# Cross-attention block with layer norms, residuals and a GELU feed-forward

A Trainium2 kernel in raw Bass, and a series of changes to it. Each change is traced through the code, then its result is given.

The kernel walks sixteen chunks of 512 rows; a slot runs the attention half of chunk c beside the feed-forward half of chunk c - 1, and `PLAN` or `PLAN_FIRST` gives each attention step a position among the groups. SP loads tiles, transposes probabilities and stores results; Pool computes `rstd`, the key and value blocks and the additions of `bv`, `bo` and `b2`; Scalar does the activations and most of the high halves; Vector does statistics, maxima and most of the low halves. The TensorE program multiplies fp16 high/low pairs with `triple` into PSUM. Many buffers share words, such as `qT` and `phl` in `qT_words`. Ordering between engines comes from counting semaphores; in the slots most targets are computed from the chunk number.

## The inputs

The reference program's inputs, by name, type and shape:

~~~text
x: float32 [8, 1024, 512]
ctx_1024: float32 [8, 64, 512]
L0_xattn_wq: float32 [512, 512]
L0_xattn_wk: float32 [512, 512]
L0_xattn_wv: float32 [512, 512]
L0_xattn_bq: float32 [512]
L0_xattn_bk: float32 [512]
L0_xattn_bv: float32 [512]
L0_xattn_wo: float32 [512, 512]
L0_xattn_bo: float32 [512]
L0_xattn_ln1_g: float32 [512]
L0_xattn_ln1_b: float32 [512]
L0_xattn_ln2_g: float32 [512]
L0_xattn_ln2_b: float32 [512]
L0_xattn_w1: float32 [512, 2048]
L0_xattn_b1: float32 [2048]
L0_xattn_w2: float32 [2048, 512]
L0_xattn_b2: float32 [512]
~~~

## The kernel

This version passes the check below. Parts that the changes do not touch are left out, as marked.

~~~python
from contextlib import ExitStack
import numpy as np
import concourse.bass as bass
from concourse import mybir
F32 = mybir.dt.float32
F16 = mybir.dt.float16
BF16 = mybir.dt.bfloat16
I32 = mybir.dt.int32
ALU = mybir.AluOpType
ACT = mybir.ActivationFunctionType
AX_X = mybir.AxisListType.X
AX_XY = mybir.AxisListType.XY
P = 128
D = 512
KT = D // P
HEADS = 16
HD = D // HEADS
GH = P // HD
BATCH = 8
SQ = 1024
SC = 64
NCTX = BATCH * SC
FF = 2048
NJ = FF // P
CHUNK = 512
TT = CHUNK // P
HALF = CHUNK // 2
NCHUNK = BATCH * SQ // CHUNK
NPAIR = HEADS // 2
EPS = 1e-5
MASKED = -(2.0 ** 120)
TINY = 1e-18
LN_SCALE = 2.0 ** 10
PROB_SCALE = 2.0 ** 14
LN_BOUND = D
LAG = 2
GROUPS = NJ + LAG
PLAN = {
    2: [("T", 0)], 4: [("T", 1)], 5: [("T", 2), ("T", 3)],
    6: [("Q", 0)], 7: [("Q", 1)], 8: [("Q", 2)], 9: [("Q", 3)],
    10: [("S", 0)], 12: [("S", 1)], 13: [("S", 2)], 15: [("S", 3)],
    16: [("E", 0), ("E", 1), ("E", 2), ("E", 3)],
    19: [("Z", 0)], 20: [("Z", 1)], 21: [("Z", 2)], 22: [("Z", 3)],
    23: [("V", 0), ("V", 1)], 25: [("V", 2), ("V", 3)],
    26: [("O", 0)], 27: [("O", 1)], 28: [("O", 2)], 29: [("O", 3), ("H", 0)],
    30: [("H", 1)], 31: [("H", 2)], 33: [("H", 3)],
}
PLAN_FIRST = {
    0: [("Q", 0)], 1: [("Q", 1)], 2: [("Q", 2)], 3: [("Q", 3)],
    4: [("S", 0)], 5: [("W", 2)], 6: [("S", 1), ("E", 0)], 7: [("W", 3)],
    8: [("S", 2), ("E", 1)], 9: [("S", 3), ("E", 2)], 10: [("E", 3)],
    12: [("Z", 0)], 13: [("Z", 1)], 14: [("Z", 2)], 15: [("Z", 3)],
    16: [("V", 0), ("V", 1)], 17: [("V", 2), ("V", 3)],
    18: [("O", 0)], 19: [("O", 1)], 20: [("O", 2)], 21: [("O", 3)],
    22: [("H", 0)], 23: [("H", 1)], 24: [("H", 2)], 25: [("H", 3)],
}
W2_SUMS_AT = (0, 1, 20, 21)
BIAS_ROWS_AT, BIAS_COLUMNS_AT = 0, 2
SCALES_AT = 3
CONV_FROM = 12
W2_SCALES_AT = 26
def wait(eng, sem, value):
    if isinstance(value, int) and value <= 0:
        return
    eng.wait_ge(sem, value)
def cross_attention_block(nc, x, context, wq, wk, wv, bq, bk, bv, wo, bo,
# ... lines 67 to 70 left out
    with ExitStack() as ctx:
        def sb(name, shape, dt):
            return ctx.enter_context(nc.sbuf_tensor(name, shape, dt))
        def sem(name):
            return ctx.enter_context(nc.semaphore(name))
        wq_hi, wq_lo = (sb(n, [P, KT, D], F16) for n in ("wq_hi", "wq_lo"))
        wo_hi, wo_lo = (sb(n, [P, KT, D], F16) for n in ("wo_hi", "wo_lo"))
        PIECE = KT * D
# ... lines 79 to 94 left out
        ARENA = 34 * D
        arena = sb("arena", [P, ARENA], F32)
        used = [0]
        def carve(words):
            used[0] += words
            assert used[0] <= ARENA
            return arena[:, used[0] - words:used[0]]
        NG = 4
# ... lines 103 to 117 left out
        hT_b = carve(KT * CHUNK)
        x1 = [v.rearrange("p (t n) -> p t n", t=TT) for v in (x1_a, x1_b)]
        hT = [v.bitcast(F16).rearrange("p (a k n) -> p a k n", a=2, k=KT) for v in (hT_a, hT_b)]
        def raw(at, n):
            return arena[:, at + n * PIECE:at + (n + 1) * PIECE].rearrange("p (k n) -> p k n", k=KT)
        ctx_raw, wk_raw, wv_raw, wq_raw, wo_raw = (raw(raw_at, n) for n in range(5))
        unused = arena[:, gelu_at + PIECE:gelu_at + PIECE + PIECE // 2].bitcast(BF16)
        w2_raw += [raw(raw2_at, n) for n in range(N2 // 2)]
        x_sb = sb("x_sb", [P, TT, D], F32)
        xhat = sb("xhat", [P, 2, D], F32)
        act_T = sb("act_T", [P, 2, KT, CHUNK], F16)
        aT_hi, aT_lo = act_T[:, 0], act_T[:, 1]
        qT_words = sb("qT", [P, 2 * KT * CHUNK], F16)
        qT = qT_words[:, :].rearrange("p (a k n) -> p a k n", a=2, k=KT)
        phl = qT_words[:, :].rearrange("p (t a n) -> p t a n", t=2, a=2)
        qT_hi, qT_lo = qT[:, 0], qT[:, 1]
        kT_sb = sb("kT_sb", [P, 2, KT, NCTX], F16)
        v_sb = sb("v_sb", [P, 2, BATCH, D], F16)
        bo_row = sb("bo_row", [P, D], F32)
        b2_row = sb("b2_row", [P, D], F32)
        ident = sb("ident", [P, P], F32)
        ident_bf = sb("ident_bf", [P, P], BF16)
# ... lines 140 to 143 left out
        NV = 6 * KT + NJ
# ... lines 145 to 154 left out
        ROUNDS = (slice(MC, MQ), slice(MQ, MO), slice(MO, M2), slice(M2, M2 + N2))
# ... lines 156 to 172 left out
        def col(n):
            return scales[:, n:n + 1]
        ff2_ps = ctx.enter_context(nc.psum_tensor("ff2_ps", [P, TT, D], F32))
        ff1_ps = ctx.enter_context(nc.psum_tensor("ff1_ps", [P, 2, CHUNK], F32))
        at_ps = ctx.enter_context(nc.psum_tensor("at_ps", [P, 2, CHUNK], F32))
# ... lines 178 to 208 left out
        out_stored = [sem(f"out_stored{t}") for t in range(TT)]
        ln_mv, ln_ve, ln_rstd, ln_out = (sem(n) for n in ("ln_mv", "ln_ve", "ln_rstd", "ln_out"))
        xb_set = sem("xb_set")
        x1b_set = sem("x1b_set")
        blk_set = sem("blk_set")
        (t_ps, q_ps, s_ps, v_ps, o_ps, h_ps, ff1_done, ff2_done) = (sem(n) for n in (
            "t_ps", "q_ps", "s_ps", "v_ps", "o_ps", "h_ps", "ff1_done", "ff2_done"))
        moves_begun = sem("moves_begun")
        z_moved = [sem(f"z_moved{t}") for t in range(TT)]
        t_hi, t_lo, q_out, q_hi, q_lo, s_max, s_sub, e_set, s_sum, s_rec, p_norm = (sem(n) for n in (
            "t_hi", "t_lo", "q_out", "q_hi", "q_lo", "s_max", "s_sub", "e_set", "s_sum", "s_rec", "p_norm"))
        z_hi, z_lo, v_hi, v_lo, x1_set, h_hi, h_lo, g_full, g_hi, g_lo, out_set = (sem(n) for n in (
            "z_hi", "z_lo", "v_hi", "v_lo", "x1_set", "h_hi", "h_lo", "g_full", "g_hi", "g_lo", "out_set"))
        ctxT_banks = [ff2_ps[:, k, :] for k in range(KT)]
        conversions = []
        def convert_pieces(raw_w, scale_at, hi, lo):
            for k in range(KT):
                conversions.append((raw_w[:, k], scale_at(k), hi[:, k], lo[:, k]))
            return len(conversions)
        CONV_K = convert_pieces(wk_raw, lambda k: col(AK), wk_hi, wk_lo)
        CONV_Q = convert_pieces(wq_raw, lambda k: gs1[:, k:k + 1], wq_hi, wq_lo)
        CONV_O = convert_pieces(wo_raw, lambda k: col(AO), wo_hi, wo_lo)
        conv_w1, conv_w2 = {}, {}
        def convert_w1(n):
            conv_w1[n] = convert_pieces(w1_raw[n], lambda k: gs2[:, k:k + 1], w1_pairs[:, n, 0], w1_pairs[:, n, 1])
        def convert_w2(n):
            conv_w2[n] = convert_pieces(w2_raw[n], lambda k: col(A2), w2_hi[:, n * KT:(n + 1) * KT],
                                        w2_lo[:, n * KT:(n + 1) * KT])
        convert_w1(0)
        CONV_FIRST = len(conversions)
# ... lines 239 to 241 left out
        def conversions_at(c, position):
            if isinstance(c, int) and c == 0:
                n = position - CONV_FROM
                return [CONV_Q + n] if 0 <= n < CONV_FIRST - CONV_Q else []
            if isinstance(c, int) and c == 1:
                if position < 4:
                    n = [position - 1] if position else []
                elif position < 7:
                    n = [2 * position - 5, 2 * position - 4]
                else:
                    n = [position + 2]
                return [CONV_FIRST + k for k in n if CONV_FIRST + k < len(conversions)]
            return []
        def plan(c, position):
            return (PLAN_FIRST if isinstance(c, int) and c == 0 else PLAN).get(position, [])
        def halves(c, t):
            return ff2_ps[:, 0:2, :] if isinstance(c, int) and c == 0 and t % 2 else at_ps[:, :, :]
        def slots(eng, slot, loads=False):
            slot(0, 0, True, False, 0)
            slot(1, 1, True, True, None)
            with eng.Fori(0, BATCH - 1 - loads) as i:
                slot(2 * i + 2, 0, True, True, i + 1)
                slot(2 * i + 3, 1, True, True, None)
            if loads:
                slot(NCHUNK - 2, 0, True, True, BATCH - 1)
                slot(NCHUNK - 1, 1, True, True, None)
            slot(NCHUNK, 0, False, True, None)
        block = ctx.enter_context(nc.Block())
        @block.sync
        def _(sp):
            sp.dma_start(ctx_raw, ctx_rows).then_inc(ctx_loaded, 16)
            sp.dma_start(wk_raw, wk.rearrange("(k p) n -> p k n", p=P)).then_inc(w_loaded[W_K], 16)
            row = 0
            for v in (bq, bk, ln1_g, ln1_b, ln2_g, ln2_b, b1):
                n = v.shape[0] // P
                sp.dma_start(vec_rows[row:row + n, :], v.rearrange("(k p) -> k p", p=P)).then_inc(vecs_loaded, 16)
                row += n
            sp.dma_start(wv_raw, wv.rearrange("(k p) n -> p k n", p=P)).then_inc(w_loaded[W_V], 16)
            sp.dma_start(bv_row, bv.rearrange("(a n) -> a n", a=1).to_broadcast([P, D])).then_inc(bv_loaded, 16)
            sp.dma_start(wq_raw, wq.rearrange("(k p) n -> p k n", p=P)).then_inc(w_loaded[W_Q], 16)
            for t in range(TT):
                sp.dma_start(x_sb[:, t], x_tiles[t]).then_inc(x_loaded[t], 16)
            for v, dst in ((bo, bo_row[:, :]), (b2, b2_row[:, :])):
                sp.dma_start(dst, v.rearrange("(a n) -> a n", a=1).to_broadcast([P, D])).then_inc(rows_loaded, 16)
            sp.dma_start(wo_raw, wo.rearrange("(k p) n -> p k n", p=P)).then_inc(w_loaded[W_O], 16)
            for n in range(N1):
                sp.dma_start(w1_raw[n], w1[:, n * D:(n + 1) * D].rearrange("(k p) n -> p k n", p=P)
                             ).then_inc(w_loaded[W_1 + n], 16)
            def load_w2(n):
                sp.dma_start(w2_raw[n], w2[n * D:(n + 1) * D, :].rearrange("(k p) n -> p k n", p=P)
                             ).then_inc(w_loaded[W_2 + n], 16)
            for n in W2_ORDER[:2]:
                load_w2(n)
            def move_values(n, batches):
                even, odd = slice(batches.start, batches.stop, 2), slice(batches.start + 1, batches.stop, 2)
                sp.wait_ge(kv_out, KT + batches.stop // 2)
                for a in range(2):
                    for half in (slice(0, SC), slice(SC, P)):
                        sp.dma_start(v_sb[half, a, odd, :], v_sb[SC:P, a, even, :]).then_inc(v_moved, 16)
                sp.wait_ge(v_moved, (6 * n + 4) * 16)
                for a in range(2):
                    sp.dma_start(v_sb[SC:P, a, even, :], v_sb[0:SC, a, even, :]).then_inc(v_moved, 16)
            move_values(0, slice(0, 2))
            move_values(1, slice(2, BATCH))
            for n in W2_ORDER[2:]:
                load_w2(n)
            def move_probs(c, t):
                sp.wait_ge(z_lo, 4 * c + t + 1)
                sp.sem_inc(moves_begun, 1)
                sp.dma_start_transpose(pT_blocks[t],
                                       phl[:, t % 2].rearrange("p a n -> p (a n)")).then_inc(z_moved[t], 16)
            def slot(c, par, attn, ff, batch):
                if attn:
                    for t in range(TT):
                        move_probs(c, t)
                if not isinstance(c, int) or c < NCHUNK - 1:
                    for t in range(TT):
                        sp.wait_ge(x1_set, 4 * c + t + 1)
                        sp.dma_start(x_sb[:, t], x_tiles[4 * c + (TT + t)]).then_inc(x_loaded[t], 16)
                if ff:
                    for t in range(TT):
                        sp.wait_ge(out_set, 4 * c + (t + 1 - TT))
                        sp.dma_start(out_tiles[4 * c + (t - TT)], x1[1 - par][:, t]).then_inc(out_stored[t], 16)
            slots(sp, slot, loads=True)
            for t in range(TT):
                sp.wait_ge(out_stored[t], 16 * NCHUNK)
        @block.gpsimd
        def _(pool):
            nc.gpsimd.memset(ident[:, :], 0.0).then_inc(pool_chain, 1)
            nc.gpsimd.memset(causal[:, :, :], 0.0).then_inc(pool_chain, 1)
            pool.wait_ge(pool_chain, 2)
            nc.gpsimd.affine_select(out=ident[:, :], in_=ident[:, :], compare_op=ALU.not_equal, fill=1.0,
                                    base=0, pattern=[[-1, P]], channel_multiplier=1).then_inc(const_set, 1)
            nc.gpsimd.affine_select(out=causal[:, :, :], in_=causal[:, :, :], compare_op=ALU.is_ge, fill=MASKED,
                                    base=0, pattern=[[0, HEADS // 2], [-1, SC]], channel_multiplier=1).then_inc(const_set, 1)
            def reduce_maxima(n):
                if n < len(ROUNDS) - 1:
                    pool.wait_ge(max_ready[n], 1)
                nc.gpsimd.partition_all_reduce(gmax[:, ROUNDS[n]], maxima[:, ROUNDS[n]], P,
                                               bass.bass_isa.ReduceOp.max).then_inc(gmax_ready[n], 1)
            def rstd_of(c, n):
                pool.wait_ge(ln_ve, 8 * c + n + 1)
                nc.gpsimd.tensor_tensor(rstd[:, n:n + 1], ve[:, n:n + 1], minus_half[:, :], ALU.pow
                                        ).then_inc(ln_rstd, 1)
            reduce_maxima(0)
            for k in range(KT):
                pool.wait_ge(wv_scaled, k + 1)
                nc.gpsimd.tensor_tensor(wv_lo[:, k], wv_raw[:, k], wv_hi[:, k], ALU.subtract).then_inc(wv_out, 1)
            reduce_maxima(1)
            pool.wait_ge(const_dve, 2)
            for m in range(KT):
                pool.wait_ge(kv_hi, m + 1)
                nc.gpsimd.tensor_tensor(kT_sb[:, 1, m], kv_full[m % 2], kT_sb[:, 0, m], ALU.subtract
                                        ).then_inc(kv_out, 1)
                rstd_of(0, m)
            def values_bias(n):
                pool.wait_ge(kv_full_set, KT + n + 1)
                nc.gpsimd.tensor_tensor(kv_full[n % 2], kv_full[n % 2], bv_row, ALU.add).then_inc(v_biased, 1)
            def values_low(n):
                pool.wait_ge(kv_hi, KT + n + 1)
                nc.gpsimd.tensor_tensor(v_sb[:, 1, 2 * n], kv_full[n % 2], v_sb[:, 0, 2 * n], ALU.subtract
                                        ).then_inc(kv_out, 1)
            for n in range(2):
                values_bias(n)
                values_low(n)
            def slot(c, par, attn, ff, batch):
                if not attn:
                    return
                first = isinstance(c, int) and c == 0
                if not first:
                    for t in range(TT):
                        rstd_of(c, t)
                def key_blocks():
                    for a in range(2):
                        keys = kT_sb[:, a, :, bass.ds(batch * SC, SC)]
                        nc.gpsimd.tensor_tensor(
                            kblk[:, a], keys.unsqueeze(2).to_broadcast([P, KT, 2, SC]),
                            mask_k[:, :].unsqueeze(1).unsqueeze(3).to_broadcast([P, KT, 2, SC]),
                            ALU.mult).then_inc(blk_set, 1)
                def value_blocks():
                    for a in range(2):
                        vals = v_sb[:, a, bass.ds(batch, 1), :].rearrange("p b (g n) -> p (b g) n", g=NPAIR)
                        nc.gpsimd.tensor_tensor(vblk[:, a], vals,
                                                mask_v[:, :].unsqueeze(1).to_broadcast([P, NPAIR, 2 * HD]),
                                                ALU.mult).then_inc(blk_set, 1)
                def add_bo():
                    for t in range(TT):
                        pool.wait_ge(ln_out, 8 * c + t + 1)
                        nc.gpsimd.tensor_tensor(x_sb[:, t], x_sb[:, t], bo_row[:, :], ALU.add).then_inc(xb_set, 1)
                def normalise(t):
                    pool.wait_ge(s_rec, 4 * c + t + 1)
                    pr = probs[t].rearrange("p (h k) -> p h k", k=SC)
                    nc.gpsimd.tensor_tensor(pr, pr, rsum[:, t, :].unsqueeze(2).to_broadcast([P, HEADS, SC]),
                                            ALU.mult).then_inc(p_norm, 1)
                def add_b2(t):
                    pool.wait_ge(ln_out, 8 * c + (TT + t + 1))
                    nc.gpsimd.tensor_tensor(x1[par][:, t], x1[par][:, t], b2_row[:, :], ALU.add
                                            ).then_inc(x1b_set, 1)
                if first:
                    key_blocks()
                    pool.wait_ge(sums_ready, 1)
                    reduce_maxima(2)
                    pool.wait_ge(v_moved, 6 * 16)
                    value_blocks()
                    for n in range(2, KT):
                        values_bias(n)
                        values_low(n)
                    for t in range(TT):
                        normalise(t)
                    pool.wait_ge(v_moved, 12 * 16)
                    pool.wait_ge(rows_loaded, 2 * 16)
                    add_bo()
                    pool.wait_ge(sums_ready, N2 + 1)
                    reduce_maxima(3)
                else:
                    if batch is not None:
                        pool.wait_ge(v_ps, 4 * c)
                        key_blocks()
                        value_blocks()
                    add_bo()
                    for t in range(TT):
                        normalise(t)
                for t in range(TT):
                    rstd_of(c, TT + t)
                    if t:
                        add_b2(t - 1)
                add_b2(TT - 1)
            slots(pool, slot)
        @block.scalar
        def _(act):
            def convert(n):
                src, scale, hi, lo = conversions[n]
                for piece in range(N2):
                    if n == conv_w2[piece] - KT:
                        act.wait_ge(conv_lo, conv_w1[piece])
                    if n == conv_w1[piece] - KT and piece >= N1 // 2:
                        act.wait_ge(conv_lo, conv_w2[piece - N1 // 2])
                nc.scalar.activation(hi, src, ACT.Copy, scale=scale).then_inc(conv_hi, 1)
            def magnitudes(n, sums_before):
                act.wait_ge(w_loaded[n], 16)
                wait(act, sums_ready, sums_before)
                src, column = (wo_raw, MO) if n == W_O else (w2_raw[n - W_2], M2 + n - W_2)
                nc.scalar.activation(unused, src.rearrange("p k n -> p (k n)"), ACT.Abs,
                                     accum_out=maxima[:, column:column + 1]).then_inc(sums_ready, 1)
            def bias_rows(n, width, into):
                act.wait_ge(bias_rows_ps[n], 1)
                nc.scalar.activation(into, bias_bank[n][:, 0:width], ACT.Copy).then_inc(bias_rows_set[n], 1)
            act.wait_ge(ctxT_ps, 1)
            act.wait_ge(scales_ready[0], 1)
            for k in range(KT):
                nc.scalar.activation(ctxT_hi[:, k], ctxT_banks[k], ACT.Copy, scale=col(AC)).then_inc(ctx_hi, 1)
                convert(k)
            bias_rows(0, P, q_full[0][:, 0:P])
            for k in range(KT):
                nc.scalar.activation(wv_hi[:, k], wv_raw[:, k], ACT.Copy, scale=col(AV))
                nc.scalar.activation(wv_raw[:, k], wv_raw[:, k], ACT.Copy, scale=col(AV)).then_inc(wv_scaled, 1)
            act.wait_ge(kv_scales_ready, 1)
            for m in range(KT):
                act.wait_ge(kv_ps, m + 1)
                if m >= 2:
                    act.wait_ge(kv_out, m - 1)
                for into, done in ((kv_full[m % 2], kv_full_set), (kT_sb[:, 0, m], kv_hi)):
                    nc.scalar.activation(into, ff1_ps[:, m % 2, :], ACT.Identity,
                                         bias=bkp[:, m:m + 1], scale=col(CK)).then_inc(done, 1)
            def step(c, par, kind, t):
                bank = at_ps[:, t % 2, :]
                if kind in "TH":
                    if kind == "H" and t == 0 and isinstance(c, int) and c == 1:
                        act.wait_ge(conv_lo, len(conversions))
                    done, into, hi = (t_ps, t_hi, aT_hi) if kind == "T" else (h_ps, h_hi, hT[par][:, 0])
                    act.wait_ge(done, 4 * c + t + 1)
                    nc.scalar.activation(hi[:, :, t * P:(t + 1) * P], bank.rearrange("p (k n) -> p k n", k=KT),
                                         ACT.Copy).then_inc(into, 1)
                elif kind == "Q":
                    act.wait_ge(q_ps, 4 * c + t + 1)
                    wait(act, q_lo, 4 * c + (t - 1))
                    nc.scalar.activation(q_full[t % 2], bank, ACT.Identity, bias=bqp[:, t:t + 1],
                                         scale=col(CQ)).then_inc(q_out, 1)
                elif kind == "W":
                    values_full(t)
                    values_high(t)
                elif kind == "E":
                    act.wait_ge(s_sub, 4 * c + t + 1)
                    nc.scalar.activation(probs[t], probs[t], ACT.Exp, scale=col(CE)).then_inc(e_set, 1)
                elif kind == "Z":
                    act.wait_ge(p_norm, 4 * c + t + 1)
                    if t < 2:
                        wait(act, z_moved[t + 2], 16 * c)
                    else:
                        act.wait_ge(z_moved[t - 2], 16 * c + 16)
                    nc.scalar.activation(phl[:, t % 2, 0], probs[t], ACT.Copy, scale=PROB_SCALE).then_inc(z_hi, 1)
                elif kind == "V":
                    act.wait_ge(v_ps, 4 * c + t + 1)
                    nc.scalar.activation(
                        aT_hi[:, 2 * (t % 2):2 * (t % 2) + 2, (t // 2) * HALF:(t // 2 + 1) * HALF],
                        bank.rearrange("p (m n) -> p m n", m=2), ACT.Copy, scale=1.0 / PROB_SCALE
                    ).then_inc(v_hi, 1)
            def values_full(n):
                act.wait_ge(kv_ps, KT + n + 1)
                act.wait_ge(kv_out, KT + n - 1)
                nc.scalar.activation(kv_full[n % 2], ff1_ps[:, n % 2, :], ACT.Copy, scale=col(CV)
                                     ).then_inc(kv_full_set, 1)
            def values_high(n):
                act.wait_ge(v_biased, n + 1)
                nc.scalar.activation(v_sb[:, 0, 2 * n], kv_full[n % 2], ACT.Copy).then_inc(kv_hi, 1)
            step(0, 0, "T", 0)
            step(0, 0, "T", 1)
            values_full(0)
            act.wait_ge(scales_ready[1], 1)
            for n in range(CONV_K, CONV_Q):
                convert(n)
# ... lines 513 to 517 left out
            magnitudes(W_O, 0)
            def slot(c, par, attn, ff, batch):
                first = isinstance(c, int) and c == 0
                for g in range(GROUPS):
                    if first and 2 * g == BIAS_ROWS_AT:
                        bias_rows(1, D, bias_rows_sb)
                    if first and 2 * g == CONV_FROM:
                        act.wait_ge(scales_ready[2], 1)
                    if ff and g < NJ:
                        act.wait_ge(ff1_done, NJ * c + (g + 1 - NJ))
                        if g >= 2:
                            act.wait_ge(g_lo, NJ * c + (g - 1 - NJ))
                        else:
                            wait(act, g_lo, NJ * c + (-NJ))
                        nc.scalar.activation(gelu_full[g % 2], ff1_ps[:, g % 2, :], ACT.Gelu,
                                             bias=b1p[:, g:g + 1], scale=col(C1)).then_inc(g_full, 1)
                    for position in (2 * g, 2 * g + 1):
                        if attn:
                            for kind, t in plan(c, position):
                                step(c, par, kind, t)
                        for n in conversions_at(c, position):
                            convert(n)
                        if first and position in W2_SUMS_AT:
                            n = W2_SUMS_AT.index(position)
                            magnitudes(W_2 + W2_ORDER[n], n + 1)
                if first:
                    act.wait_ge(scales_ready[3], 1)
            slots(act, slot)
        @block.vector
        def _(dve):
            links = [0]
            def link(ins):
                links[0] += 1
                ins.then_inc(chain, 1)
                dve.wait_ge(chain, links[0])
# ... lines 553 to 564 left out
            nc.vector.tensor_copy(ident_bf[:, :], ident[:, :]).then_inc(const_dve, 1)
            def norm_stats(c, n, src):
                nc.vector.bn_stats(stats[:, n, :], src)
                nc.vector.drain()
                nc.vector.bn_aggr(mv[:, n, :], stats[:, n, :]).then_inc(ln_mv, 1)
                dve.wait_ge(ln_mv, 8 * c + n + 1)
                nc.vector.tensor_scalar(ve[:, n:n + 1], mv[:, n, 1:2], EPS, LN_SCALE ** -2, ALU.add, ALU.mult
                                        ).then_inc(ln_ve, 1)
            def norm_apply(c, n, src):
                dve.wait_ge(ln_rstd, 8 * c + n + 1)
                k = n % TT
                if n < 2:
                    wait(dve, h_ps, 4 * c + (n - 1))
                elif n < TT:
                    dve.wait_ge(t_ps, 4 * c + (n - 1))
                elif k < 2:
                    dve.wait_ge(t_ps, 4 * c + (k + 3))
                else:
                    dve.wait_ge(h_ps, 4 * c + (k - 1))
                nc.vector.tensor_scalar(xhat[:, k % 2, :], src, mv[:, n, 0:1], rstd[:, n:n + 1],
                                        ALU.subtract, ALU.mult).then_inc(ln_out, 1)
            def low(lo, src, factor, hi, done):
                nc.vector.scalar_tensor_tensor(lo, src, factor, hi, ALU.mult, ALU.subtract).then_inc(done, 1)
            def convert(n):
                src, scale, hi, lo = conversions[n]
                dve.wait_ge(conv_hi, n + 1)
                low(lo, src, scale, hi, conv_lo)
            def absmax(n, src, axis=AX_X, done=None):
                nc.vector.tensor_reduce(maxima[:, n:n + 1], src, axis, ALU.max, apply_absolute_value=True
                                        ).then_inc(done or chain, 1)
                links[0] += done is None
            dve.wait_ge(ctx_loaded, 16)
# ... lines 597 to 608 left out
            absmax(MBV, bv_row, done=max_ready[0])
            def bounds(first, last=None):
                return bound[:, first:(first if last is None else last) + 1]
            def a(first, last=None):
                return power[:, first:(first if last is None else last) + 1]
            def r(first, last=None):
                return inverse[:, first:(first if last is None else last) + 1]
            def gm(first, last=None):
                return gmax[:, first:(first if last is None else last) + 1]
            def sc(first, last=None):
                return scales[:, first:(first if last is None else last) + 1]
            def times(out, *terms):
                src, *rest = terms
                if len(rest) == 1:
                    link(nc.vector.tensor_scalar(out, src, rest[0], None, ALU.mult))
                else:
                    link(nc.vector.tensor_scalar(out, src, rest[0], rest[1], ALU.mult, ALU.mult))
            def powers(first, last):
                link(nc.vector.tensor_scalar(a(first, last).bitcast(I32), bounds(first, last).bitcast(I32),
                                             0x7F800000, None, ALU.bitwise_and))
                link(nc.vector.reciprocal(r(first, last), a(first, last)))
# ... lines 630 to 646 left out
            def query_bias():
                dve.wait_ge(w_loaded[W_Q], 16)
                absmax(MQ, wq_raw, AX_XY)
                dve.wait_ge(biases_ps[0], 1)
                link(nc.vector.tensor_tensor(bqp[:, :], bias_cols[0][:, 0:P:P // KT], cols[:, BQ:BQ + KT], ALU.add))
                absmax(MBQ, bqp[:, :], done=max_ready[1])
            def first_stats(t):
                dve.wait_ge(x_loaded[t], 16)
                norm_stats(0, t, x_sb[:, t])
            def query_scales():
# ... lines 657 to 673 left out
            def feed_forward_maximum(n):
                dve.wait_ge(w_loaded[W_1 + n], 16)
                absmax(M1 + n, w1_raw[n], AX_XY)
            def feed_forward_bias():
                dve.wait_ge(biases_ps[1], 1)
                link(nc.vector.tensor_tensor(
                    b1p[:, :].rearrange("p (n b) -> p b n", b=KT),
                    bias_cols[1].rearrange("p (b n r) -> p b n r", b=KT, n=N1)[:, :, :, 0],
                    cols[:, B1F:B1F + NJ].rearrange("p (n b) -> p b n", b=KT), ALU.add))
                absmax(MB1, b1p[:, :], done=max_ready[2])
# ... lines 684 to 699 left out
            def w2_scales():
                dve.wait_ge(gmax_ready[3], 1)
                link(nc.vector.reduce_max(bounds(L2), gm(M2, M2 + N2 - 1), AX_X))
                link(nc.vector.tensor_scalar(bounds(L2), bounds(L2), TINY, None, ALU.max))
                powers(L2, L2)
                times(sc(C2), a(LBG), a(L2), 2.0 ** -27)
                nc.vector.tensor_scalar(sc(A2), r(L2), 2.0 ** 13, None, ALU.mult).then_inc(scales_ready[3], 1)
                dve.wait_ge(scales_ready[3], 1)
            def T_step(c, t):
                dve.wait_ge(t_hi, 4 * c + t + 1)
                rows = slice(t * P, (t + 1) * P)
                low(aT_lo[:, :, rows], at_ps[:, t % 2, :].rearrange("p (k n) -> p k n", k=KT), 1.0,
                    aT_hi[:, :, rows], t_lo)
                if t < 2:
                    norm_apply(c, t + 2, x_sb[:, t + 2])
# ... lines 715 to 726 left out
                    if position == BIAS_COLUMNS_AT:
                        feed_forward_bias()
                    if position == SCALES_AT:
                        feed_forward_scales()
                    if position == W2_SCALES_AT:
                        w2_scales()
                for n in conversions_at(c, position):
                    convert(n)
            def slot(c, par, attn, ff, batch):
                if attn and not (isinstance(c, int) and c == 0):
                    for t in range(TT):
                        dve.wait_ge(x_loaded[t], 16 * (c + 1))
                        norm_stats(c, t, x_sb[:, t])
                        if t >= 2:
                            norm_apply(c, t - 2, x_sb[:, t - 2])
                def step(kind, t):
                    bank = at_ps[:, t % 2, :]
                    tiles = bank.rearrange("p (k n) -> p k n", k=KT)
                    if kind == "T":
                        T_step(c, t)
                    elif kind == "H":
                        dve.wait_ge(h_hi, 4 * c + t + 1)
                        rows = slice(t * P, (t + 1) * P)
                        low(hT[par][:, 1, :, rows], tiles, 1.0, hT[par][:, 0, :, rows], h_lo)
                        if t < 2:
                            norm_apply(c, TT + t + 2, x1[par][:, t + 2])
                    elif kind == "Q":
                        dve.wait_ge(q_out, 4 * c + t + 1)
                        nc.vector.tensor_copy(qT_hi[:, t], q_full[t % 2]).then_inc(q_hi, 1)
                        dve.wait_ge(q_hi, 4 * c + t + 1)
                        nc.vector.tensor_tensor(qT_lo[:, t], q_full[t % 2], qT_hi[:, t], ALU.subtract).then_inc(q_lo, 1)
                    elif kind == "S":
                        dve.wait_ge(s_ps, 4 * c + t + 1)
                        scores = halves(c, t).rearrange("p a (h k) -> p (a h) k", k=SC)
                        nc.vector.tensor_reduce(smax[:, t, :], scores, AX_X, ALU.max).then_inc(s_max, 1)
                        dve.wait_ge(s_max, 4 * c + t + 1)
                        nc.vector.tensor_tensor(probs[t].rearrange("p (h k) -> p h k", k=SC), scores,
                                                smax[:, t, :].unsqueeze(2).to_broadcast([P, HEADS, SC]),
                                                ALU.subtract).then_inc(s_sub, 1)
                    elif kind == "E":
                        dve.wait_ge(e_set, 4 * c + t + 1)
                        nc.vector.reduce_sum(ssum[:, t, :], probs[t].rearrange("p (h k) -> p h k", k=SC), AX_X
                                             ).then_inc(s_sum, 1)
                        dve.wait_ge(s_sum, 4 * c + t + 1)
                        nc.vector.reciprocal(rsum[:, t, :], ssum[:, t, :]).then_inc(s_rec, 1)
                    elif kind == "Z":
                        dve.wait_ge(z_hi, 4 * c + t + 1)
                        low(phl[:, t % 2, 1], probs[t], PROB_SCALE, phl[:, t % 2, 0], z_lo)
                    elif kind == "V":
                        dve.wait_ge(v_hi, 4 * c + t + 1)
                        cut = (slice(None), slice(2 * (t % 2), 2 * (t % 2) + 2),
                               slice((t // 2) * HALF, (t // 2 + 1) * HALF))
                        low(aT_lo[cut], bank.rearrange("p (m n) -> p m n", m=2), 1.0 / PROB_SCALE, aT_hi[cut], v_lo)
                    elif kind == "O":
                        dve.wait_ge(o_ps, 4 * c + t + 1)
                        dve.wait_ge(xb_set, 4 * c + t + 1)
                        wait(dve, out_stored[t], 16 * c + (-16))
                        nc.vector.scalar_tensor_tensor(x1[par][:, t], bank, col(CO), x_sb[:, t],
                                                       ALU.mult, ALU.add).then_inc(x1_set, 1)
                        dve.wait_ge(x1_set, 4 * c + t + 1)
                        norm_stats(c, TT + t, x1[par][:, t])
                        if t in (1, 2):
                            norm_apply(c, TT + t - 1, x1[par][:, t - 1])
# ... lines 790 to 804 left out
                    aside(c, 2 * g + 1)
                if ff:
                    for t in range(TT):
                        dve.wait_ge(ff2_done, 4 * c + (t + 1 - TT))
                        if t == 0:
                            dve.wait_ge(x1b_set, 4 * c)
                        old = x1[1 - par][:, t]
                        nc.vector.scalar_tensor_tensor(old, ff2_ps[:, t, :], col(C2), old, ALU.mult, ALU.add
                                                       ).then_inc(out_set, 1)
            slots(dve, slot)
        @block.tensor
        def _(pe):
            def triple(out_ap, pairs):
                last, n = None, 3 * len(pairs)
                i = 0
                for (s_hi, s_lo), (m_hi, m_lo) in pairs:
                    for s, m in ((s_hi, m_hi), (s_hi, m_lo), (s_lo, m_hi)):
                        last = nc.tensor.matmul(out_ap, s, m, start=(i == 0), stop=(i == n - 1))
                        i += 1
                return last
# ... lines 825 to 842 left out
            def bias_columns(n, width, rows):
                pe.wait_ge(bias_rows_set[n], 1)
                for b in range(width // P):
                    last = nc.tensor.transpose(bias_cols[n][:, b * P:(b + 1) * P], rows[:, b * P:(b + 1) * P],
                                               ident[:, :])
                last.then_inc(biases_ps[n], 1)
# ... lines 849 to 852 left out
            def transposes(source, bank, done):
                for k in range(KT):
                    last = nc.tensor.transpose(bank[:, k * P:(k + 1) * P], source[:, k * P:(k + 1) * P],
                                               ident[:, :])
                last.then_inc(done, 1)
            def T_step(c, t):
                pe.wait_ge(ln_out, 8 * c + t + 1)
                if t < 2:
                    wait(pe, h_lo, 4 * c + (t - 1))
                else:
                    pe.wait_ge(t_lo, 4 * c + (t - 1))
                transposes(xhat[:, t % 2, :], at_ps[:, t % 2, :], t_ps)
            pe.wait_ge(ctx_lo, KT)
            pe.wait_ge(conv_lo, CONV_K)
            for m in range(KT):
                if m >= 2:
# ... lines 869 to 885 left out
            for t in range(2, TT):
                values(t - 2)
                T_step(0, t)
            pe.wait_ge(conv_lo, CONV_Q)
            pe.wait_ge(const_set, 2)
            pe.wait_ge(const_dve, 3)
            def slot(c, par, attn, ff, batch):
                def step(kind, t):
                    bank = at_ps[:, t % 2, :]
# ... lines 895 to 899 left out
                    elif kind == "Q":
# ... lines 901 to 904 left out
                        triple(bank, [((wq_hi[:, k, rows], wq_lo[:, k, rows]), (aT_hi[:, k], aT_lo[:, k]))
                                      for k in range(KT)]).then_inc(q_ps, 1)
                    elif kind == "S":
                        if t == 0:
# ... lines 909 to 920 left out
                        for g in range(KT):
                            for i, (s, a) in enumerate(((0, 0), (0, 1), (1, 0))):
                                for e in range(2):
                                    half = slice(SC * e, SC * (e + 1))
                                    last = nc.tensor.matmul(halves(c, t)[:, e, g * P:(g + 1) * P], qT[half, s, g, rows],
                                                            kblk[half, a, g].rearrange("p h k -> p (h k)"),
                                                            start=(i == 0 and not masked),
                                                            stop=(i == 2 and (g == KT - 1 or not masked)))
                        last.then_inc(s_ps, 1)
                    elif kind == "V":
                        if t == 0:
# ... lines 932 to 948 left out
                    elif kind == "O":
                        if t == 0:
                            if isinstance(c, int) and c == 0:
                                pe.wait_ge(conv_lo, CONV_O)
                            pe.wait_ge(v_lo, 4 * c + 4)
                        elif t >= 2:
# ... lines 955 to 957 left out
                    elif kind == "H":
                        pe.wait_ge(ln_out, 8 * c + (TT + t + 1))
                        if t < 2:
                            pe.wait_ge(x1_set, 4 * c + (t + 3))
# ... lines 962 to 965 left out
                for g in range(GROUPS):
# ... lines 967 to 973 left out
                    if ff and g < NJ:
                        if g % KT == 0 and isinstance(c, int) and c == 1:
                            pe.wait_ge(conv_lo, conv_w1[g // KT])
                        if g == 0:
                            pe.wait_ge(h_lo, 4 * c)
# ... lines 979 to 989 left out
                    if ff and g >= LAG:
# ... lines 991 to 994 left out
                        if isinstance(c, int) and c == 1:
                            pe.wait_ge(conv_lo, conv_w2[j // KT] - KT + j % KT + 1)
                        pair = g_pair[j % NG]
                        for t in range(TT):
# ... lines 999 to 1008 left out
INPUTS = ["x", "ctx_1024"] + ["L0_xattn_" + n for n in (
    "wq", "wk", "wv", "bq", "bk", "bv", "wo", "bo", "ln1_g", "ln1_b", "ln2_g", "ln2_b", "w1", "b1", "w2", "b2")]
def kernel(**inputs):
# ... lines 1012 to 1015 left out
    for name in INPUTS:
        a = np.ascontiguousarray(inputs[name])
        arrays[f"in_{name}"] = a
        args.append(nc.dram_tensor(f"in_{name}", a.shape, mybir.dt.from_np(a.dtype), kind="ExternalInput").ap())
    out = nc.dram_tensor("out_x", (BATCH, SQ, D), F32, kind="ExternalOutput").ap()
# ... lines 1021 to 1024 left out
~~~

## The check

Each version is built for the chip and then run in the instruction-level simulator with its race detector on. The run must end, and the outputs must be finite and agree with the reference within bounds. A version can fail by a data race (a PSUM bank conflict among them), a semaphore race, a deadlock, NaN or inf, wrong values, a read of memory that it has not written, or a refusal by the build. The simulator fills memory that was never written with NaN and refuses most reads of bytes that still belong to an earlier tile.

## Change 1, to the kernel above

~~~diff
--- before.py
+++ after.py
@@ -33,17 +33,20 @@
 LN_SCALE = 2.0 ** 10
 PROB_SCALE = 2.0 ** 14
 LN_BOUND = D
-LAG = 2
+LAG = 3
 GROUPS = NJ + LAG
 PLAN = {
-    2: [("T", 0)], 4: [("T", 1)], 5: [("T", 2), ("T", 3)],
-    6: [("Q", 0)], 7: [("Q", 1)], 8: [("Q", 2)], 9: [("Q", 3)],
-    10: [("S", 0)], 12: [("S", 1)], 13: [("S", 2)], 15: [("S", 3)],
-    16: [("E", 0), ("E", 1), ("E", 2), ("E", 3)],
-    19: [("Z", 0)], 20: [("Z", 1)], 21: [("Z", 2)], 22: [("Z", 3)],
-    23: [("V", 0), ("V", 1)], 25: [("V", 2), ("V", 3)],
-    26: [("O", 0)], 27: [("O", 1)], 28: [("O", 2)], 29: [("O", 3), ("H", 0)],
-    30: [("H", 1)], 31: [("H", 2)], 33: [("H", 3)],
+    0: [("T", 0)], 2: [("T", 1)], 4: [("T", 2), ("T", 3)],
+    7: [("Q", 0), ("Q", 1), ("Q", 2), ("Q", 3)],
+    8: [("S", 0)], 10: [("S", 1)], 11: [("E", 0), ("E", 1)], 12: [("S", 2)],
+    13: [("U", 0), ("U", 1)], 14: [("S", 3)],
+    15: [("Z", 0), ("Z", 1), ("L", 0), ("L", 1), ("E", 2), ("E", 3)],
+    16: [("U", 2), ("U", 3)],
+    18: [("Z", 2)], 19: [("Z", 3), ("L", 2), ("L", 3)],
+    20: [("V", 0), ("V", 1)], 23: [("V", 2), ("V", 3)],
+    25: [("O", 0), ("O", 1), ("O", 2), ("O", 3)],
+    27: [("H", 0)], 28: [("H", 1)], 29: [("N", 0), ("N", 1)], 30: [("H", 2)],
+    31: [("H", 3), ("N", 2), ("N", 3)], 33: [("A", 0), ("A", 1)],
 }
 PLAN_FIRST = {
     0: [("Q", 0)], 1: [("Q", 1)], 2: [("Q", 2)], 3: [("Q", 3)],
@@ -423,10 +426,10 @@
                         normalise(t)
                 for t in range(TT):
                     rstd_of(c, TT + t)
-                    if t:
-                        add_b2(t - 1)
-                add_b2(TT - 1)
-            slots(pool, slot)
+                if not isinstance(c, int) or c < NCHUNK - 1:
+                    for t in range(TT):
+                        rstd_of(c + 1, t)
+            slots(pool, slot, loads=True)
         @block.scalar
         def _(act):
             def convert(n):
@@ -486,6 +489,7 @@
                 elif kind == "Z":
                     act.wait_ge(p_norm, 4 * c + t + 1)
                     if t < 2:
+                        act.wait_ge(s_ps, 4 * c + TT)
                         wait(act, z_moved[t + 2], 16 * c)
                     else:
                         act.wait_ge(z_moved[t - 2], 16 * c + 16)
~~~

The change sets LAG to 3, replaces PLAN with one using the new kinds U, L, N and A, drops Pool's add_b2 calls, adds rstd_of for the next chunk, and makes Z wait on s_ps. Two things are to be checked: whether each ln_rstd count still stands for the rstd column that norm_apply reads, and whether x1b_set reaches the 4 * c that Vector's output step awaits.

`rstd_of(c, n)` waits for `ln_ve` at `8 * c + n + 1`, writes column n of `rstd` and adds one to `ln_rstd`. Pool's slot 0 now ends with `rstd_of(c + 1, t)`, which fills columns 0 to 3 for chunk 1 and takes `ln_rstd` from 8 to 12. Slot 1 still opens with `rstd_of(c, t)` and writes the same columns again.

Before that second pass Pool has seen `ln_ve` at 12, raised by `norm_stats` of tile 3. Vector's opening block runs `norm_apply(1, 0)` before that and `norm_apply(1, 1)` after it. The latter awaits only `ln_rstd` at 10 and `h_ps` at 4, so its read of `rstd[:, 1:2]` and Pool's second write are unordered: a data race. The rewritten value is the same, but the four surplus counts let `norm_apply(1, 4)` pass its wait for 13 on chunk 0's column, which could harm a chip.

`x1b_set` is raised in `add_b2`, whose calls are gone. Pool supplies none of the 4 that Vector awaits at the end of slot 1, a second fault met after that slot's opening.

Verdict: it fails with a data race.

Result: the version failed with a data race.

~~~text
RaceCondition: Single-core race (core 0)
WRITE(rstd) without proper synchronization with prior op READ(rstd) which is DVE instruction #178, but this WRITE is only synchronized with DVE instructions through #177.
Prior Instruction I-1804 : DVE TensorScalarPtr wait:S[h_ps]>=4 out=[dt.float32@xhat_set+512:[[1024, 128], [1, 512]]] in=[dt.float32@x_sb_set+512:[[2048, 128], [1, 512]], dt.float32@mv_set+2:[[16, 128], [1, 1]], dt.float32@rstd_set+1:[[8, 128], [1, 1]]] op0=AluOpType.subtract reverse0=False op1=AluOpType.mult reverse1=False apply_transpose=False is_tensor_scalar_addr=False is_scalar_tensor_tensor=False is_tensor_tensor_scan=False negate_second_output=False  update:S[ln_out]++1
[cut]
~~~

## Change 2, to the kernel above

~~~diff
--- before.py
+++ after.py
@@ -423,10 +423,10 @@
                         normalise(t)
                 for t in range(TT):
                     rstd_of(c, TT + t)
-                    if t:
-                        add_b2(t - 1)
-                add_b2(TT - 1)
-            slots(pool, slot)
+                if not isinstance(c, int) or c < NCHUNK - 1:
+                    for t in range(TT):
+                        rstd_of(c + 1, t)
+            slots(pool, slot, loads=True)
         @block.scalar
         def _(act):
             def convert(n):
@@ -466,8 +466,6 @@
             def step(c, par, kind, t):
                 bank = at_ps[:, t % 2, :]
                 if kind in "TH":
-                    if kind == "H" and t == 0 and isinstance(c, int) and c == 1:
-                        act.wait_ge(conv_lo, len(conversions))
                     done, into, hi = (t_ps, t_hi, aT_hi) if kind == "T" else (h_ps, h_hi, hT[par][:, 0])
                     act.wait_ge(done, 4 * c + t + 1)
                     nc.scalar.activation(hi[:, :, t * P:(t + 1) * P], bank.rearrange("p (k n) -> p k n", k=KT),
~~~

The change drops Pool's add_b2 calls, adds rstd_of for the next chunk at the slot's end, and removes Scalar's conv_lo wait before chunk 1's first H. Two things are to be checked: whether Pool supplies ln_rstd and x1b_set in the counts and order Vector relies on, and whether all conversions have read their arena words before H writes hT[par] in chunk 1.

Each `rstd_of` adds one to `ln_rstd`. Pool's slot 0 closes with `rstd_of(c + 1, t)`, lifting the count from 8 to 12, and slot 1 opens with `rstd_of(c, t)` for the same four columns, lifting it to 16. By then Pool has seen `ln_ve` at 12, from tile 3 of chunk 1. In Vector's opening block `norm_apply(1, 1)` follows that tile's `norm_stats`, and it awaits only `ln_rstd` at 10 and `h_ps` at 4. Its read of `rstd[:, 1:2]` and Pool's second write are unordered: a data race. The bits match, but the surplus lets `norm_apply(1, 4)` pass its wait for 13 on a stale column, so a chip can be harmed too. `x1b_set` gets nothing from Pool, and Vector's wait for 4 ends slot 1, later.

Chunk 1 has 28 conversions, the last at position 25. H of tile 0 stands at 29 and needs `ln_out` at 13, which Vector raises in O of tile 1 at 27, behind those `low` calls on its FIFO queue. The removed wait was implied.

Verdict: it fails with a data race.

Result: the version failed with a data race.

~~~text
RaceCondition: Single-core race (core 0)
WRITE(rstd) without proper synchronization with prior op READ(rstd) which is DVE instruction #178, but this WRITE is only synchronized with DVE instructions through #177.
Prior Instruction I-1795 : DVE TensorScalarPtr wait:S[h_ps]>=4 out=[dt.float32@xhat_set+512:[[1024, 128], [1, 512]]] in=[dt.float32@x_sb_set+512:[[2048, 128], [1, 512]], dt.float32@mv_set+2:[[16, 128], [1, 1]], dt.float32@rstd_set+1:[[8, 128], [1, 1]]] op0=AluOpType.subtract reverse0=False op1=AluOpType.mult reverse1=False apply_transpose=False is_tensor_scalar_addr=False is_scalar_tensor_tensor=False is_tensor_tensor_scan=False negate_second_output=False  update:S[ln_out]++1
[cut]
~~~

## Change 3, to the kernel above

This one passes the check and is taken as given; a later change starts from it.

~~~diff
--- before.py
+++ after.py
@@ -33,26 +33,30 @@
 LN_SCALE = 2.0 ** 10
 PROB_SCALE = 2.0 ** 14
 LN_BOUND = D
-LAG = 2
+LAG = 3
 GROUPS = NJ + LAG
 PLAN = {
-    2: [("T", 0)], 4: [("T", 1)], 5: [("T", 2), ("T", 3)],
-    6: [("Q", 0)], 7: [("Q", 1)], 8: [("Q", 2)], 9: [("Q", 3)],
-    10: [("S", 0)], 12: [("S", 1)], 13: [("S", 2)], 15: [("S", 3)],
-    16: [("E", 0), ("E", 1), ("E", 2), ("E", 3)],
-    19: [("Z", 0)], 20: [("Z", 1)], 21: [("Z", 2)], 22: [("Z", 3)],
-    23: [("V", 0), ("V", 1)], 25: [("V", 2), ("V", 3)],
-    26: [("O", 0)], 27: [("O", 1)], 28: [("O", 2)], 29: [("O", 3), ("H", 0)],
-    30: [("H", 1)], 31: [("H", 2)], 33: [("H", 3)],
+    0: [("T", 0)], 2: [("T", 1)], 4: [("T", 2), ("T", 3)],
+    7: [("Q", 0), ("Q", 1), ("Q", 2), ("Q", 3)],
+    8: [("S", 0)], 10: [("S", 1)], 11: [("E", 0), ("E", 1)], 12: [("S", 2)],
+    13: [("U", 0), ("U", 1)], 14: [("S", 3)],
+    15: [("Z", 0), ("Z", 1), ("L", 0), ("L", 1), ("E", 2), ("E", 3)],
+    16: [("U", 2), ("U", 3)],
+    18: [("Z", 2)], 19: [("Z", 3), ("L", 2), ("L", 3)],
+    20: [("V", 0), ("V", 1)], 23: [("V", 2), ("V", 3)],
+    25: [("O", 0), ("O", 1), ("O", 2), ("O", 3)],
+    27: [("H", 0)], 28: [("H", 1)], 29: [("N", 0), ("N", 1)], 30: [("H", 2)],
+    31: [("H", 3), ("N", 2), ("N", 3)], 33: [("A", 0), ("A", 1)],
 }
 PLAN_FIRST = {
     0: [("Q", 0)], 1: [("Q", 1)], 2: [("Q", 2)], 3: [("Q", 3)],
-    4: [("S", 0)], 5: [("W", 2)], 6: [("S", 1), ("E", 0)], 7: [("W", 3)],
-    8: [("S", 2), ("E", 1)], 9: [("S", 3), ("E", 2)], 10: [("E", 3)],
-    12: [("Z", 0)], 13: [("Z", 1)], 14: [("Z", 2)], 15: [("Z", 3)],
+    4: [("S", 0)], 5: [("W", 2)], 6: [("S", 1), ("E", 0), ("U", 0)], 7: [("W", 3)],
+    8: [("S", 2), ("E", 1), ("U", 1)], 9: [("S", 3), ("E", 2), ("U", 2)], 10: [("E", 3), ("U", 3)],
+    12: [("Z", 0), ("L", 0)], 13: [("Z", 1), ("L", 1)], 14: [("Z", 2), ("L", 2)], 15: [("Z", 3), ("L", 3)],
     16: [("V", 0), ("V", 1)], 17: [("V", 2), ("V", 3)],
     18: [("O", 0)], 19: [("O", 1)], 20: [("O", 2)], 21: [("O", 3)],
     22: [("H", 0)], 23: [("H", 1)], 24: [("H", 2)], 25: [("H", 3)],
+    27: [("N", 0), ("N", 1)], 28: [("N", 2), ("N", 3)], 30: [("A", 0), ("A", 1)],
 }
 W2_SUMS_AT = (0, 1, 20, 21)
 BIAS_ROWS_AT, BIAS_COLUMNS_AT = 0, 2
@@ -365,12 +369,7 @@
                 values_bias(n)
                 values_low(n)
             def slot(c, par, attn, ff, batch):
-                if not attn:
-                    return
                 first = isinstance(c, int) and c == 0
-                if not first:
-                    for t in range(TT):
-                        rstd_of(c, t)
                 def key_blocks():
                     for a in range(2):
                         keys = kT_sb[:, a, :, bass.ds(batch * SC, SC)]
@@ -393,10 +392,14 @@
                     pr = probs[t].rearrange("p (h k) -> p h k", k=SC)
                     nc.gpsimd.tensor_tensor(pr, pr, rsum[:, t, :].unsqueeze(2).to_broadcast([P, HEADS, SC]),
                                             ALU.mult).then_inc(p_norm, 1)
-                def add_b2(t):
-                    pool.wait_ge(ln_out, 8 * c + (TT + t + 1))
-                    nc.gpsimd.tensor_tensor(x1[par][:, t], x1[par][:, t], b2_row[:, :], ALU.add
-                                            ).then_inc(x1b_set, 1)
+                def add_b2():
+                    pool.wait_ge(ln_out, 8 * c)
+                    for t in range(TT):
+                        nc.gpsimd.tensor_tensor(x1[1 - par][:, t], x1[1 - par][:, t], b2_row[:, :], ALU.add
+                                                ).then_inc(x1b_set, 1)
+                if not attn:
+                    add_b2()
+                    return
                 if first:
                     key_blocks()
                     pool.wait_ge(sums_ready, 1)
@@ -416,17 +419,20 @@
                 else:
                     if batch is not None:
                         pool.wait_ge(v_ps, 4 * c)
+                        pool.wait_ge(q_ps, 4 * c + 1)
                         key_blocks()
                         value_blocks()
+                    pool.wait_ge(s_ps, 4 * c + 1)
                     add_bo()
+                    add_b2()
                     for t in range(TT):
                         normalise(t)
                 for t in range(TT):
                     rstd_of(c, TT + t)
-                    if t:
-                        add_b2(t - 1)
-                add_b2(TT - 1)
-            slots(pool, slot)
+                if not isinstance(c, int) or c < NCHUNK - 1:
+                    for t in range(TT):
+                        rstd_of(c + 1, t)
+            slots(pool, slot, loads=True)
         @block.scalar
         def _(act):
             def convert(n):
@@ -486,6 +492,7 @@
                 elif kind == "Z":
                     act.wait_ge(p_norm, 4 * c + t + 1)
                     if t < 2:
+                        act.wait_ge(s_ps, 4 * c + TT)
                         wait(act, z_moved[t + 2], 16 * c)
                     else:
                         act.wait_ge(z_moved[t - 2], 16 * c + 16)
@@ -763,13 +770,18 @@
                         nc.vector.tensor_tensor(probs[t].rearrange("p (h k) -> p h k", k=SC), scores,
                                                 smax[:, t, :].unsqueeze(2).to_broadcast([P, HEADS, SC]),
                                                 ALU.subtract).then_inc(s_sub, 1)
-                    elif kind == "E":
+                    elif kind == "N" and not last:
+                        dve.wait_ge(x_loaded[t], 16 * (c + 2))
+                        norm_stats(c + 1, t, x_sb[:, t])
+                    elif kind == "A" and not last:
+                        norm_apply(c + 1, t, x_sb[:, t])
+                    elif kind == "U":
                         dve.wait_ge(e_set, 4 * c + t + 1)
                         nc.vector.reduce_sum(ssum[:, t, :], probs[t].rearrange("p (h k) -> p h k", k=SC), AX_X
                                              ).then_inc(s_sum, 1)
                         dve.wait_ge(s_sum, 4 * c + t + 1)
                         nc.vector.reciprocal(rsum[:, t, :], ssum[:, t, :]).then_inc(s_rec, 1)
-                    elif kind == "Z":
+                    elif kind == "L":
                         dve.wait_ge(z_hi, 4 * c + t + 1)
                         low(phl[:, t % 2, 1], probs[t], PROB_SCALE, phl[:, t % 2, 0], z_lo)
                     elif kind == "V":
@@ -811,7 +823,7 @@
                         old = x1[1 - par][:, t]
                         nc.vector.scalar_tensor_tensor(old, ff2_ps[:, t, :], col(C2), old, ALU.mult, ALU.add
                                                        ).then_inc(out_set, 1)
-            slots(dve, slot)
+            slots(dve, slot, loads=True)
         @block.tensor
         def _(pe):
             def triple(out_ap, pairs):
~~~

## Change 4, on top of change 3

~~~diff
--- before.py
+++ after.py
@@ -740,12 +740,7 @@
                 for n in conversions_at(c, position):
                     convert(n)
             def slot(c, par, attn, ff, batch):
-                if attn and not (isinstance(c, int) and c == 0):
-                    for t in range(TT):
-                        dve.wait_ge(x_loaded[t], 16 * (c + 1))
-                        norm_stats(c, t, x_sb[:, t])
-                        if t >= 2:
-                            norm_apply(c, t - 2, x_sb[:, t - 2])
+                last = isinstance(c, int) and c == NCHUNK - 1
                 def step(kind, t):
                     bank = at_ps[:, t % 2, :]
                     tiles = bank.rearrange("p (k n) -> p k n", k=KT)
~~~

The change removes the norm_stats and norm_apply block that opens Vector's slot and defines `last` there as the test for the final chunk. Two things are to be checked: whether N, A and T_step together normalise every tile of each later chunk once, in the order ln_rstd and ln_out count, and whether x_sb[:, t] holds chunk c + 1's unmodified tile when N reads it.

Slot c calls `norm_stats(c + 1, ...)` in N for tiles 0 to 3 and `norm_apply(c + 1, ...)` in A for tiles 0 and 1; `T_step` for tiles 0 and 1 of the next slot applies tiles 2 and 3. In `PLAN` O stands at 25, H at 27 to 31, N at 29 and 31, A at 33. Vector thus raises `ln_ve` to `8 * c + 8` in O, then to `8 * c + 12` in N, the order in which Pool runs `rstd_of(c, TT + t)` and `rstd_of(c + 1, t)`. From chunk 1 on, `ln_out` gets two each from A, T, O and H, eight per chunk. `PLAN_FIRST` keeps this order. `last` holds only for chunk 15, passed as an int by `loads=True`, and Pool stops at the same bound.

N waits for `x_loaded[t]` at `16 * (c + 2)`: one initial load and one per slot. SP issues slot c's load after `x1_set` shows that O has read the old tile, and before its `out_set` waits. Pool's `add_bo` changes the new tile only after `ln_out` at `8 * (c + 1) + t + 1`, thus after `norm_apply` read it. N reads unmodified rows.

Verdict: it passes the check.

Result: the version passed the check.

## Change 5, on top of change 4

~~~diff
--- before.py
+++ after.py
@@ -492,7 +492,6 @@
                 elif kind == "Z":
                     act.wait_ge(p_norm, 4 * c + t + 1)
                     if t < 2:
-                        act.wait_ge(s_ps, 4 * c + TT)
                         wait(act, z_moved[t + 2], 16 * c)
                     else:
                         act.wait_ge(z_moved[t - 2], 16 * c + 16)
~~~

The change removes Scalar's wait for s_ps to reach 4 * c + TT before the Z steps of tiles 0 and 1. Two things are to be checked: whether the S matmuls of all four tiles have read qT before Z writes phl over the same qT_words, and whether the z_moved waits keep each half of phl intact until its transposing DMA has read it.

`qT` and `phl` are two views of `qT_words`. `phl[:, 0, 0]` is its first 1024 elements, the same words as `qT_hi[:, 0:2]`, where the S matmuls of tile 3 read columns 384 to 511. In `PLAN` position 15 lists Z 0 and Z 1 before E 2 and E 3, so on Scalar's FIFO queue Z 0 follows E 1, which awaited `s_sub` at `4 * c + 2`. Z 0 also awaits `p_norm` at `4 * c + 1`, from `normalise(0)`, which follows Vector's U 0 at position 13. Vector passed S 2 at 12, so this path proves `s_ps` at `4 * c + 3`; S 3 stands at 14. In chunk 1 Z 0 can therefore write probabilities over query columns that tile 3's matmuls still read: a data race, with wrong scores on a chip. Chunk 0 escapes, since `PLAN_FIRST` puts E 3 at 10 and Z 0 at 12.

Z 0 and Z 1 await `z_moved[t + 2]` at `16 * c`, and Z 2 and Z 3 await `z_moved[t - 2]` at `16 * c + 16`. Each is the full completion count of the transposing DMA, so this place holds, yet for Z 0 and Z 1 it says nothing of PE's reads in this chunk.

Verdict: it fails with a data race.

Result: the version failed with a data race.

~~~text
RaceCondition: Single-core race (core 0)
WRITE(qT) without proper synchronization with prior op READ(qT) which is PE instruction #707, but this WRITE is only synchronized with PE instructions through #704.
Prior Instruction I-4058 :  PE Matmult out=[dt.float32@at_ps_set:[[1024, 128], [1, 128]]] in=[dt.float16@arena_set+2560:[[34816, 64], [1, 128]], dt.float16@qT_set+384:[[4096, 64], [1, 128]]] start_tensor_calc=False stop_tensor_calc=False tile_size=(64, 128) tile_position=(0, 0) 
Current Instruction I-999 : ACT Activation wait:S[z_moved2]>=16 out=[dt.float16@qT_set:[[4096, 128], [1, 1024]]] in=[dt.float32@arena_set+2048:[[17408, 128], [1, 1024]], 0, 16384, 0] func=ActivationFunctionType.Copy  update:S[z_hi]++1
~~~

## Change 6, on top of change 4

~~~diff
--- before.py
+++ after.py
@@ -56,7 +56,6 @@
     16: [("V", 0), ("V", 1)], 17: [("V", 2), ("V", 3)],
     18: [("O", 0)], 19: [("O", 1)], 20: [("O", 2)], 21: [("O", 3)],
     22: [("H", 0)], 23: [("H", 1)], 24: [("H", 2)], 25: [("H", 3)],
-    27: [("N", 0), ("N", 1)], 28: [("N", 2), ("N", 3)], 30: [("A", 0), ("A", 1)],
 }
 W2_SUMS_AT = (0, 1, 20, 21)
 BIAS_ROWS_AT, BIAS_COLUMNS_AT = 0, 2
@@ -369,7 +368,12 @@
                 values_bias(n)
                 values_low(n)
             def slot(c, par, attn, ff, batch):
+                if not attn:
+                    return
                 first = isinstance(c, int) and c == 0
+                if not first:
+                    for t in range(TT):
+                        rstd_of(c, t)
                 def key_blocks():
                     for a in range(2):
                         keys = kT_sb[:, a, :, bass.ds(batch * SC, SC)]
~~~

The change removes the N and A entries from PLAN_FIRST, returns early from Pool's slot when attn is false, and restores rstd_of(c, t) at the start of later slots. Two things are to be checked: whether chunk 1's norm_stats still run, so that ln_ve reaches what rstd_of awaits, and whether x1b_set reaches the 4 * c awaited by Vector's output step in the slot without attention.

`ln_ve` stands at 8 after slot 0: four from `first_stats` and four from the O steps. In the version it starts from, chunk 1's `norm_stats` came from N in `PLAN_FIRST`, now removed; N in slot 1 serves chunk 2. Pool ends slot 0 in `rstd_of(1, 0)`, which awaits `ln_ve` at 9. Vector enters slot 1 with T of tile 0 at position 0 and awaits `t_hi` at 5. Scalar, which raises it, awaits `t_ps` at 5. PE's `T_step(1, 0)` awaits `ln_out` at 9, while chunk 0 left it at 8. Vector's next `norm_apply` stands behind its own `t_hi` wait, and its next `norm_stats`, in O at 25, stands behind it too. The circle closes, and SP stays parked at its `z_lo` wait: a deadlock.

`add_b2` now runs only in slots 1 to 15, because the early return precedes the call in slot 16. That gives 60 increments of `x1b_set` against the 64 that Vector awaits there, a second fault. The restored `rstd_of(c, t)` also repeats the slot-end calls. Both lie beyond Pool's stall at the end of slot 0.

Verdict: it deadlocks.

Result: the version deadlocked.

~~~text
DeadlockException: Deadlock detected!
simulate(): machine quiescent with 20 timeline(s) still parked — deadlock:
  core 0 I-116: parked on SemWait { wait: SyncWait { sync_type: semaphore, id: 195, ant_name: Some("z_lo"), wait_mode: sem_ge_imm, wait_value: Some(5), wait_reg: None }, receive_overhead_ns: 0 }
  core 0 I-1808: parked on SemWait { wait: SyncWait { sync_type: semaphore, id: 183, ant_name: Some("t_hi"), wait_mode: sem_ge_imm, wait_value: Some(5), wait_reg: None }, receive_overhead_ns: 7 }
  core 0 I-1810: parked on DeviceAcquire { device: Engine { engine: DVE, component: WAIT_STAGE }, role: OTHER, parts: DeviceParts { mask: 65535, mode: 0 } }
[cut]
~~~
